# A change to a kernel

A Trainium2 kernel in raw Bass. Each change is traced through the code before it is run; then its result is given, and at the end why.

## The inputs

The reference program's inputs, by name, type and shape:

~~~text
x: float32 [1250, 768]
src: int32 [41250]
dst: int32 [41250]
L0_gnn_W: float32 [768, 768]
L0_gnn_b: float32 [768]
L1_gnn_W1: float32 [768, 1024]
L1_gnn_a_src1: float32 [4, 256]
L1_gnn_a_dst1: float32 [4, 256]
L1_gnn_b1: float32 [1024]
L1_gnn_g1: float32 [1024]
L1_gnn_be1: float32 [1024]
L1_gnn_Wr1: float32 [768, 1024]
L1_gnn_br1: float32 [1024]
L1_gnn_W2: float32 [1024, 768]
L1_gnn_a_src2: float32 [1, 768]
L1_gnn_a_dst2: float32 [1, 768]
L1_gnn_b2: float32 [768]
L1_gnn_g2: float32 [768]
L1_gnn_be2: float32 [768]
L1_gnn_Wr2: float32 [1024, 768]
L1_gnn_br2: float32 [768]
~~~

## The kernel

This version passes the check below. Parts that the changes do not touch are left out, as marked.

~~~python
from contextlib import ExitStack
import concourse.bass as bass
from concourse import mybir
P = 128
N = 1250
T = -(-N // P)
NP = T * P
LAST = N - (T - 1) * P
E = 41250
ET = -(-E // P)
D = 768
KD = D // P
H, HID = 4, 256
HC = H * HID
KH = HC // P
HS = HID + 2
XS = D + 2
WSCALE = 64.0
# ... lines 19 to 22 left out
WD = 16
NB = NP // WD
SUBS = P // WD
# ... lines 26 to 49 left out
C1 = 5
W1C = C1 * P
PSLOTS = 5
ESLOTS = 6
# ... lines 54 to 61 stand in the diff
EARLY = len(NORM_AT)
# ... lines 63 to 67 left out
HALVES = T // C1
E2SLOTS, F2SLOTS = 4, 2
AHEAD = 2
# ... lines 71 to 77 stand in the diff
    return banks_read(users[-1] // C1, users[-1] % C1 + 1) if users else 0
def banks_read(ch, n):
    return ch * 2 * C1 + n
# ... lines 81 to 83 left out
KB = 1024
def gnn_program(nc, x, src, dst, W0, b0, W1, a_src1, a_dst1, b1, g1, be1, Wr1, br1,
                W2, a_src2, a_dst2, b2, g2, be2, Wr2, br2, out):
    dt = mybir.dt
    f32, f16, bf16, i32, i16, u16 = dt.float32, dt.float16, dt.bfloat16, dt.int32, dt.int16, dt.uint16
# ... lines 89 to 91 left out
    with ExitStack() as ctx:
        def sem(name):
            return ctx.enter_context(nc.semaphore(name))
        ARENA = 207 * KB
        arena = ctx.enter_context(nc.sbuf_tensor("arena", [P, ARENA // 4], f32))
        psum = ctx.enter_context(nc.psum_tensor("psum", [P, 8 * 512], f32))
        def at(byte, shape, dtype, parts=P):
            n = 1
            for s in shape:
                n *= s
            size = n * bytes_of[dtype]
            assert byte % 4 == 0 and byte + size <= ARENA, (byte, shape)
            v = arena[0:parts, byte // 4:byte // 4 + -(-size // 4)]
            if dtype != f32:
                v = v.bitcast(dtype)
            v = v[:, 0:n]
            if len(shape) == 2:
                v = v.rearrange("p (a b) -> p a b", a=shape[0])
            elif len(shape) == 3:
                v = v.rearrange("p (a b c) -> p a b c", a=shape[0], b=shape[1])
            return v
        pos = 0
        def small(shape, dtype, parts=P):
            nonlocal pos
            v = at(pos, shape, dtype, parts)
            n = 1
            for s in shape:
                n *= s
            pos += -(-n * bytes_of[dtype] // 4) * 4
            return v
        ident = small([P], f32)
# ... lines 123 to 126 left out
        ones_h = small([2], f16)
        half = small([T], f32)
# ... lines 129 to 135 stand in the diff
        stats = small([2, 6], f32)
        mv = small([2], f32)
        veps = small([1], f32)
        rstd = small([1], f32)
# ... lines 140 to 150 left out
        uv = small([8, T], f32)
# ... lines 152 to 161 left out
        par_rows = at(4 * KB, [4, HC], f32)
        CT = at(20 * KB, [T, NP], u16)
        assert T * NP * 2 == 25 * KB
# ... lines 165 to 173 stand in the diff
        assert 4 * ETP + 4 * NB <= 16 * 10 * T + 8 * C1
        RING = G * (T * WD + P) * 2
        ring_key = [at(4 * KB + i * RING, [GP, T * WD, 2], f16) for i in range(KSLOTS)]
# ... lines 177 to 210 left out
        x1t_hi = at(95 * KB, [KD, NP], f16)
        x1t_lo = at(110 * KB, [KD, NP], f16)
# ... lines 213 to 216 left out
        xl = [xl_pairs[h // 2][:, h % 2] for h in range(H)]
        a_junk = at(180 * KB, [8, HID], bf16)
# ... lines 219 to 234 stand in the diff
        w2 = [w2_rows[:, k] for k in range(KH - 1)] + [w2_last]
        assert 45 * KB + (KH - 1) * W2_ROW <= 66 * KB + 64
# ... lines 237 to 271 left out
        p_deg, p_flag = bank(7, 2 * T), psum[0:1, 512 * 7 + 32:512 * 7 + 33]
        p_neg = [psum[:, 512 * i:512 * i + NP // 2].bitcast(f16) for i in (6, 0)]
# ... lines 274 to 279 stand in the diff
        p_row2 = [psum[:, 3072:3072 + W2C], psum[:, 0:W2C]]
# ... lines 281 to 287 stand in the diff
        uv_d = nc.dram_tensor("uv_scratch", [8 * NP], f32).ap()
# ... lines 289 to 303 stand in the diff
            ln2_var ln2_rstd r2_in0 r2_in1 r2_used out_ok out_dma
            par_b0 par_a1s par_a1d par_br1 par_b1 par_g1 par_be1 par_a2s par_a2d par_br2 par_b2 par_g2 par_be2
# ... lines 306 to 310 left out
            def steps_done(new=0):
                nonlocal here
                here += new
                return here + before
# ... lines 315 to 340 left out
        def _(sp):
# ... lines 342 to 348 left out
            def weights(i, ks=None):
                for k in ks if ks is not None else range(W_ROWS[i][1]):
                    q = W_FIRST[i] + k
                    slots = len(W_STAGE[i])
                    before = q - (slots if k >= slots else 6)
                    if before >= 0:
                        sp.wait_ge(S["w_hi"], before + 1)
                        sp.wait_ge(S["w_lo"], before + 1)
                    sp.dma_start(W_STAGE[i][k % slots], W_ROWS[i][0][k * P:(k + 1) * P, :]).then_inc(S[f"w_in{q % 6}"], 16)
# ... lines 358 to 382 left out
            for h in range(3):
                sp.dma_start(as_row[h], everywhere(as_d[h * NP:(h + 1) * NP])).then_inc(S[f"asr{h}"], 16)
            sp.wait_ge(S["w_lo"], W_FIRST[3])
            dot_row(0)
            dot_row(1)
            def rows(c, h):
                sp.wait_ge(S["uv_free"], c * H + h + 1)
# ... lines 390 to 397 stand in the diff
                    sp.wait_ge(S["uv_rows"], 1)
                    sp.dma_start(uv_d.rearrange("(r p) -> r p", p=P), rows_sb).then_inc(S["uv_dram"], 16)
# ... lines 400 to 417 stand in the diff
            residual(1)
# ... lines 419 to 423 left out
            sp.wait_ge(S["w2a_ok"], KH - 1)
            weights(3, [0])
            sp.wait_ge(S["w2a_ok"], KH)
            weights(3, [1])
            for name, row, slot in (("par_br2", br2, 3), ("par_be2", be2, 2)):
                sp.dma_start(par_rows[:, slot, 0:D], everywhere(row)).then_inc(S[name], 16)
            sp.dma_start(r_early, x1_d[0]).then_inc(S["xb_in0"], 16)
            rows(1, 1)
            rows(1, 2)
            weights(3, [2])
            rows(1, 3)
            residual(2)
            residual(3)
            weights(3, range(3, KH))
            sp.wait_ge(S["larger_ok"], 2 * H * T)
            weights(4, [0, 1])
            residual(4)
            weights(4, [2, 3])
            residual(5)
            residual(6)
            weights(4, [4, 5])
            residual(7)
            weights(4, [6, 7])
            residual(8)
            residual(9)
            def r2_store(t):
                sp.wait_ge(S["r2_sb"], t + 1)
                sp.dma_start(r2_d[t], r_early if t < AHEAD_R else r2_st[t % 2]).then_inc(S[f"r2_out{t % 2}"], 16)
# ... lines 452 to 458 stand in the diff
            sp.wait_ge(S["neg_out"], 16)
            sp.wait_ge(S["xl2_done"], T)
            for t in range(T):
                sp.dma_start(neg2[t], neg_d[:, t * NP:(t + 1) * NP]).then_inc(S[f"x_in{t}"], 16)
# ... lines 463 to 476 left out
            for m in range(2):
                cols = slice(m * D // 2, (m + 1) * D // 2)
# ... lines 479 to 482 left out
        def _(pool):
# ... lines 484 to 493 left out
            pool.memset(ident, 0.0).then_inc(S["ident_ok"], 1)
            pool.memset(ident_w, 0.0).then_inc(S["ident_ok"], 1)
            pool.wait_ge(S["ident_ok"], 2)
            for m, shift, width in ((ident, 0, P), (ident_w, SELF, SELF + T * WD)):
                pool.affine_select(out=m, in_=m, compare_op=ALU.not_equal, fill=1.0, base=shift,
                                   pattern=[[-1, width]], channel_multiplier=1).then_inc(S["ident_ok"], 1)
            pool.wait_ge(S["ident_ok"], 4)
            pool.tensor_scalar(less_h, ident_h, -1.0, None, ALU.mult).then_inc(S["iotas"], 1)
# ... lines 502 to 516 stand in the diff
            pool.wait_ge(S["dinv_ok"], 1)
            pool.tensor_tensor(dinv, deg, half, ALU.pow).then_inc(S["dinv_ok"], 1)
            pool.sem_inc(S["gcn_rstd"], 1)
            with pool.Fori(0, T) as t:
# ... lines 521 to 530 stand in the diff
            pool.wait_ge(S["w_lo"], W_FIRST[2])
            for pair in xl_pairs:
# ... lines 533 to 557 stand in the diff
                    pool.memset(xl2_hi[:, :, D:D + 2], 1.0).then_inc(S["xl2_ones"], 1)
            pool.wait_ge(S["h1_ok"], T)
            param("par_g2", g2, 1, D)
# ... lines 561 to 573 left out
        def _(pe):
            pe.wait_ge(S["ident_ok"], 4)
            pe.wait_ge(S["keys_prep"], 2)
            for g in range(EG):
# ... lines 578 to 593 stand in the diff
                    pe.wait_ge(S["h_read"], t - 1)
                else:
                    pe.wait_ge(S["ident_ok"], 4)
# ... lines 597 to 612 left out
            def product(o, lhs, rhs, t, kn, width, ks=None, begun=False):
                for k in ks or range(kn):
                    for n, part in enumerate(lhs):
                        for m, w in enumerate(rhs[:2 - n]):
                            for a in range(0, width, 512):
                                b = min(a + 512, width)
                                ins = pe.matmul(o[:, a:b], part[:, k, ds(t * P, P)], w[:, k, a:b],
                                                start=(not begun and k == 0 and n == 0 and m == 0), stop=(k == kn - 1 and n == 1))
                return ins
            NODE_PARTS = {"hh": (xt_hi, w0_hi), "lh": (xt_lo, w0_hi), "hl": (xt_hi, w0_lo)}
            def node_parts(t, k, names, counted=False):
                for name in names:
                    part, w = NODE_PARTS[name]
# ... lines 626 to 657 left out
            def count_block(b, counted):
# ... lines 659 to 663 left out
                t, row = b // SUBS, b % SUBS * WD
# ... lines 665 to 707 left out
            for q in range(T * KD - HELD, T * KD):
# ... lines 709 to 715 stand in the diff
            with pe.Fori(0, T // 2) as i:
# ... lines 717 to 735 left out
            pe.sem_inc(S["x1t_lo_ok"], 2)
            pe.sem_inc(S["xl_read"], 2)
# ... lines 738 to 743 left out
            for what, t, *k in X1_ORDER:
# ... lines 745 to 757 left out
                elif what == "part":
                    if k[0] == 0:
                        if t == 0:
                            pe.wait_ge(S["gcn_read"], T + 2)
                            pe.wait_ge(S["w_lo"], W_FIRST[2])
                        pe.wait_ge(S["x1t_lo_ok"], t + 3)
                        pe.wait_ge(S["xl_read"], t + 1)
# ... lines 765 to 767 left out
                elif t >= 2:
                    pe.wait_ge(S["x1t_lo_ok"], t + 3)
# ... lines 770 to 792 stand in the diff
                for k in ks:
                    for n, part in enumerate((h1t_hi[t], h1t_lo[t])):
                        for m, w in enumerate(rhs[:2 - n]):
# ... lines 796 to 799 left out
            def xl2_tile(t):
                pe.wait_ge(S["h1t_lo_ok"], t + 1)
                product2(p_x[X2_SLOT[t]], t, W2_WIDE, range(KH), XS).then_inc(S["xl2_done"], 1)
# ... lines 803 to 809 stand in the diff
            def attend1(n):
                ch, k = n // T, n % T
                pe.wait_ge(S["pf_ok"], n + 1)
# ... lines 813 to 820 stand in the diff
            for n in range(H * T):
                attend1(n)
            for n in range(H * T):
# ... lines 824 to 854 left out
            for t in range(AHEAD_R, T):
# ... lines 856 to 861 left out
                elif t in UV2_AT:
                    half = UV2_AT.index(t)
# ... lines 864 to 891 left out
        def _(act):
            def cast(out_, in_, signal, scale=1.0):
                act.activation(out_, in_, ACT.Copy, scale=scale).then_inc(signal, 1)
            def weights(i, ks=None):
                for k in ks if ks is not None else range(W_ROWS[i][1]):
                    q = W_FIRST[i] + k
                    act.wait_ge(S[f"w_in{q % 6}"], 16 * (q // 6 + 1))
                    cast(W_PARTS[i][0][k], W_STAGE[i][k % len(W_STAGE[i])], S["w_hi"], WSCALE)
# ... lines 900 to 927 left out
            for t in range(T):
# ... lines 929 to 931 left out
                act.activation(hs_hi[:, t, :], h_sb[:, t, :], ACT.Copy, scale=dinv[:, t:t + 1]).then_inc(S["hs_hi_ok"], 1)
            act.wait_ge(S["hs_lo_ok"], T)
            weights(1)
            for what, t, *_ in X1_ORDER:
                if what == "tr":
                    act.wait_ge(S["x1_tr"], t + 1)
                    cast(x1t_hi[:, :, t * P:(t + 1) * P], p_tr[t % 2].rearrange("p (k n) -> p k n", k=KD), S["x1t_hi_ok"])
                elif what == "xl":
# ... lines 940 to 958 stand in the diff
                    first = ATT_BANKS[ch][a]
                    act.activation(ssum[:, a:b], p_att[:, first:first + b - a, HID:HID + 1].rearrange("p j n -> p (j n)"), ACT.Copy)
                for j in range(C1):
                    cast(att[ch // H * C1 + j][:, ch % H * HID:(ch % H + 1) * HID], p_att[:, ATT_BANKS[ch][j], 0:HID], S["att_read"])
            def scale(ch):
                act.wait_ge(S["rsum_ok"], ch + 1)
                act.wait_ge(S["att_read"], banks_read(ch, C1))
                for j in range(C1):
                    part = att[ch // H * C1 + j][:, ch % H * HID:(ch % H + 1) * HID]
                    act.activation(part, part, ACT.Copy, scale=rsum[:, j:j + 1]).then_inc(S["att_read"], 1)
            def exps(n):
                ch, k, s = n // T, n % T, n % ESLOTS
                if k == EVICT_AT and ch:
                    evict(ch - 1)
                if k == SCALE_AT and ch:
                    scale(ch - 1)
                act.wait_ge(S["larger_ok"], n + 1)
# ... lines 976 to 982 stand in the diff
                if n in W2_AT:
                    k = W2_AT.index(n)
                    act.wait_ge(S["p_free"], (H + 1 + (k > 2) + (k == KH - 1)) * T)
                    weights(3, [k])
                    if k == KH - 1:
                        act.wait_ge(S["w2a_split"], 2)
# ... lines 989 to 1017 stand in the diff
            act.wait_ge(S["as2_rows"], 1)
            cast(as2_row[:, 0:1024], p_as2[0], S["asr2"])
            cast(as2_row[:, 1024:NP], p_as2[1], S["asr2"])
            def shift_rows(half):
                act.wait_ge(S["uv2_rows"], half + 1)
                for part, row in enumerate((u2_row, v2_row)):
                    cast(row[:, half * W2C:(half + 1) * W2C], p_row2[part], S["uvr2"])
            def exps2(n):
                half, k = n // T, n % T
# ... lines 1027 to 1052 left out
        def _(dve):
            steps_done, enter_loop, leave_loop = step_count()
            def weights(i, ks=None):
                for k in ks if ks is not None else range(W_ROWS[i][1]):
                    q = W_FIRST[i] + k
                    dve.wait_ge(S[f"w_in{q % 6}"], 16 * (q // 6 + 1))
                    dve.wait_ge(S["w_hi"], q + 1)
                    dve.scalar_tensor_tensor(W_PARTS[i][1][k], W_STAGE[i][k % len(W_STAGE[i])], WSCALE, W_PARTS[i][0][k],
                                             ALU.mult, ALU.subtract).then_inc(S["w_lo"], 1)
# ... lines 1062 to 1064 left out
            dve.tensor_reduce(tmm[:, 0, :], dst_f, axis=AX.X, op=ALU.min).then_inc(S["keys_prep"], 1)
            dve.tensor_reduce(tmm[:, 1, :], dst_f, axis=AX.X, op=ALU.max).then_inc(S["keys_prep"], 1)
# ... lines 1067 to 1070 left out
            dve.scalar_tensor_tensor(key_f, hi_i, float(KS), dst_f, ALU.mult, ALU.add).then_inc(S["keys_prep"], 1)
            dve.tensor_copy(lo_f, lo_i).then_inc(S["keys_prep"], 1)
# ... lines 1073 to 1076 left out
            dve.wait_ge(S["iotas"], 1)
# ... lines 1078 to 1084 stand in the diff
            dve.scalar_tensor_tensor(r_b, p_min, thr[:, 1:2], r_a, ALU.is_lt, ALU.mult).then_inc(S["dve"], 1)
            dve.wait_ge(S["dve"], steps_done(1))
            dve.scalar_tensor_tensor(r_c, r_b, -RANGE_BIG, t_io, ALU.mult, ALU.add).then_inc(S["dve"], 1)
            dve.wait_ge(S["dve"], steps_done(1))
            dve.scalar_tensor_tensor(r_d, t_io, 1.0, r_b, ALU.add, ALU.mult).then_inc(S["dve"], 1)
# ... lines 1090 to 1094 left out
            dve.tensor_scalar(span[:, 0:1], span[:, 0:1], RANGE_BIG, None, ALU.add).then_inc(S["dve"], 1)
            dve.wait_ge(S["dve"], steps_done(1))
            dve.tensor_scalar(span[:, 1:2], span[:, 1:2], 1.0, None, ALU.max).then_inc(S["dve"], 1)
            dve.wait_ge(S["dve"], steps_done(1))
# ... lines 1099 to 1110 stand in the diff
            dve.tensor_tensor(groups, end_t, first_t, ALU.subtract).then_inc(S["dve"], 1)
            dve.wait_ge(S["dve"], steps_done(1))
            dve.tensor_scalar(groups, groups, float(G - 1), float(G_INVERSE), ALU.add, ALU.mult).then_inc(S["dve"], 1)
# ... lines 1114 to 1117 left out
            dve.tensor_scalar(g_latest, groups, float(-G), float(ETP), ALU.mult, ALU.add).then_inc(S["dve"], 1)
# ... lines 1119 to 1130 left out
            def xt_low(t):
                dve.wait_ge(S["xt_hi_ok"], t + 1)
                cols = slice(t * P, (t + 1) * P)
# ... lines 1134 to 1153 left out
            def low_counts(t):
                dve.wait_ge(S["blk_free"], (t + 1) * SUBS)
                cols = slice(t * P, (t + 1) * P)
                dve.tensor_tensor(c_lo[:, t], CT[:, :, cols], c_hi[:, :, cols], ALU.subtract).then_inc(S["clo_ok"], 1)
# ... lines 1158 to 1166 left out
                    dve.tensor_scalar(key_s[(t + 1) % 2], key_s[t % 2], float(-P), None, ALU.add).then_inc(S["key_shift"], 1)
# ... lines 1168 to 1173 left out
            dve.wait_ge(S["deg_done"], T)
            dve.tensor_copy(deg_hi, p_deg[:, 0:T]).then_inc(S["dve"], 1)
            dve.wait_ge(S["dve"], steps_done(1))
            dve.tensor_tensor(deg, p_deg[:, T:2 * T], deg_hi, ALU.add).then_inc(S["dinv_ok"], 1)
            dve.wait_ge(S["dinv_ok"], 1)
            dve.tensor_scalar(zz[:, 0, :], deg, float(F16_EXACT), None, ALU.is_gt).then_inc(S["dve"], 1)
# ... lines 1180 to 1186 stand in the diff
                dve.scalar_tensor_tensor(hs_lo[:, t, :], h_sb[:, t, :], dinv[:, t:t + 1], hs_hi[:, t, :],
                                         ALU.mult, ALU.subtract).then_inc(S["hs_lo_ok"], 1)
            def moments(y, width, signal):
# ... lines 1190 to 1193 left out
                dve.bn_aggr(mv, stats.rearrange("p a b -> p (a b)")).then_inc(S["dve"], 1)
# ... lines 1195 to 1218 left out
                dve.tensor_scalar(neg[:, t, :], p_neg[t % 2], 0.0, NEG_BIG, ALU.is_equal, ALU.mult).then_inc(S["neg_ok"], 1)
# ... lines 1220 to 1235 left out
            def xl_evict(t):
                for i, pair in enumerate(xl_pairs):
                    cols = slice(2 * i * HID, 2 * (i + 1) * HID)
# ... lines 1239 to 1241 left out
            for what, t, *_ in X1_ORDER:
# ... lines 1243 to 1246 left out
                elif what == "xl":
# ... lines 1248 to 1254 left out
                    weights(2, WR1_AT.get(t, ()))
            dve.wait_ge(S["dve"], steps_done())
            dve.tensor_scalar(asd, asd_w, 1 / WSCALE, None, ALU.mult).then_inc(S["as_ok"], 1)
# ... lines 1258 to 1265 stand in the diff
                dve.wait_ge(S[f"w2a_in{k % 2}"], 16 * (k // 2 + 1))
# ... lines 1267 to 1308 left out
            def xl2_low(t):
                p = p_x[X2_SLOT[t]]
                dve.wait_ge(S["xl2_hi_ok"], t + 1)
                dve.tensor_scalar(asd[:, 0:2, t:t + 1].rearrange("p j a -> p (j a)"), p[:, D:XS], 1 / WSCALE, None, ALU.mult).then_inc(S["dve"], 1)
                steps_done(1)
                dve.scalar_tensor_tensor(xl2_lo[:, t, 0:D], p[:, 0:D], 1 / WSCALE, xl2_hi[:, t, 0:D],
                                         ALU.mult, ALU.subtract).then_inc(S["xl2_lo_ok"], 1)
# ... lines 1316 to 1320 left out
            def larger(n):
                ch, k, s = n // T, n % T, n % ESLOTS
# ... lines 1323 to 1331 left out
            def make_weights(n):
                ch, k, s = n // T, n % T, n % ESLOTS
# ... lines 1334 to 1340 left out
                dve.scalar_tensor_tensor(pf[n % PSLOTS], ee[s], 1.0, CT[:, k, ds(ch // H * W1C, W1C)],
                                         ALU.min, ALU.mult).then_inc(S["pf_ok"], 1)
            def norm_start(t):
# ... lines 1344 to 1362 stand in the diff
            for n in range(H * T):
                if n in DOT_AT:
# ... lines 1365 to 1375 stand in the diff
                    norm_start(NORM_AT[n])
                make_weights(H * T + n)
                if n in NORM_AT:
                    norm_end(NORM_AT[n])
            def xb_sum(t):
                xb = r_early if t < AHEAD_R else xb_ld[t % 2]
                dve.wait_ge(S[f"xb_in{t % 2}"], 16 * (t // 2 + 1))
                dve.tensor_tensor(xb, xb, par_rows[:, 3, 0:D], ALU.add).then_inc(S["dve"], 1)
                dve.wait_ge(S["dve"], steps_done(1))
            def r2_evict(t):
                dve.wait_ge(S["r2_done"], t + 1)
                if t >= 2:
# ... lines 1388 to 1437 stand in the diff
            xb_sum(2)
            xl2_low(9)
# ... lines 1440 to 1462 left out
            for n in range(HALVES * T):
                half, k, e = n // T, n % T, ee1[n % E2SLOTS]
# ... lines 1465 to 1491 left out
            def finish(first, end, n, read):
# ... lines 1493 to 1537 left out
                for j in js:
                    for m in range(2 if end == T else 1):
                        cols = slice(m * D // 2, (m + 1) * D // 2) if end == T else slice(0, D)
# ... lines 1541 to 1565 left out
~~~

## The check

Each version is built for the chip and then run in the instruction-level simulator with its race detector on. The run must end, and the outputs must be finite and agree with the reference within bounds. A version can fail by a data race, a semaphore race, a deadlock, NaN or inf, wrong values, a read of memory that it has not written, or a refusal by the build. The simulator fills memory that was never written with NaN and refuses most reads of bytes that still belong to an earlier tile.

## Change 1, to the kernel above

~~~diff
--- before.py
+++ after.py
@@ -54,8 +54,10 @@
 LEAD = 2
 EVICT_AT, SUMS_AT, SCALE_AT = 4, 5, 8
 NORM_AT = {9: 0, 18: 1}
-TR_AT = {11: 0, 20: 1}
-H1_AT = {19: 0, 29: 1}
+Z_AT = {13: 0, 22: 1}
+TR_AT = {12: 0, 21: 1}
+RELU_AT = {20: 0, 29: 1}
+H1_AT = {22: 0, 31: 1}
 W2_AT = (21, 23, 25, 28, 31, 33, 35, 38)
 DOT_AT = {12: 4, 20: 5, 28: 6, 36: 7}
 EARLY_DOTS = KH - len(DOT_AT)
@@ -71,7 +73,8 @@
 PAIRS = 3
 LAST_CUT = D + 1 - 512
 R2_AFTER = {1: 5, 4: 6, 7: 7, 10: 8, 13: 9}
-ATT_BANKS = [[(ch * C1 + j) % 8 for j in range(C1)] for ch in range(H)]
+R1_CUTS = (0, 512, 1024, N)
+ATT_BANKS = [[(5 + ch * C1 + j) % 8 for j in range(C1)] for ch in range(H)]
 ATT_BANKS += [[(4 + ch * C1 + j) % 6 for j in range(C1)] for ch in range(H)]
 def bank_reader(ch, j):
     users = [c * C1 + i for c in range(ch) for i in range(C1) if ATT_BANKS[c][i] == ATT_BANKS[ch][j]]
@@ -129,7 +132,6 @@
         flag_i = small([1], i32)
         over = small([1], f32)
         ones_f = small([1], f32)
-        not_first = small([1], f32)
         deg = small([T], f32)
         deg_hi = small([T], f32)
         dinv = small([T], f32)
@@ -165,9 +167,10 @@
         assert 4 * ETP <= 16 * 10 * T and pos >= late_pos + 16 * 10 * T
         less_h = at(125 * KB, [P], f16)
         tmm = at(125 * KB + 256, [2, EG], f32)
-        ones_row = at(206 * KB + 768, [P], f16, 2)
-        br1_parts = at(154 * KB, [HC], f16, 2)
-        br1_less = at(184 * KB, [HC // 2], f32, 2)
+        par_lines = at(154 * KB, [P], f32, 3 * KH)
+        par_cols = at(206 * KB + 768, [3 * KH], f32)
+        ln_scale = at(206 * KB + 768 + 96, [T], f32)
+        ln_bias = at(206 * KB + 768 + 96 + 4 * T, [T], f32)
         lo_s = at(late_pos, [2 * ETP], i16)
         key_s = [at(204 * KB + 4 * ETP * i, [2 * ETP], i16) for i in range(2)]
         packed = at(late_pos + 4 * ETP, [NB], i32, 1)
@@ -219,16 +222,16 @@
         wr1_hi = at(126 * KB, [KD, HC], f16)
         wr1_lo = at(138 * KB, [KD, HC], f16)
         wstr1 = [at(150 * KB, [HC], f32), at(65 * KB + 256, [HC], f32)]
-        as_row = [at(b * KB, [NP], f32) for b in (156, 161, 180)]
+        as_row = [at(b * KB, [NP], f32) for b in (156, 161, 181)]
         junk = [at(166 * KB + 2560 * i, [NP], bf16) for i in range(2)]
-        r_st = [at(172 * KB, [HC], f32), at(176 * KB, [HC], f32)]
+        r_st = [at(171 * KB, [N], f32), at(176 * KB, [N], f32)]
         pf = [at(66 * KB + 64 + 2560 * i, [W1C], f32) for i in range(PSLOTS)]
         ee = [at(79 * KB + 2560 * i, [W1C], f32) for i in range(ESLOTS)]
         att = [at((b + 4 * j) * KB, [HC], f32) for b in (95, 126) for j in range(C1)]
-        r_ld = [at(115 * KB, [HC], f32), at(119 * KB, [HC], f32)]
+        r_ld = [at(115 * KB, [KH, P], f32), at(119 * KB, [KH, P], f32)]
         h1t_hi = [at((b + 2 * j) * KB, [KH, P], f16) for b in (146, 95) for j in range(C1)]
         h1t_lo = [at((b + 2 * j) * KB, [KH, P], f16) for b in (156, 105) for j in range(C1)]
-        uv_row = [[at(b * KB + 2560 * i, [W1C], f32) for i in range(2)] for b in (180, 166)]
+        uv_row = [[at(b * KB + 2560 * i, [W1C], f32) for i in range(2)] for b in (181, 166)]
         W2_ROW = 2 * 2 * XS
         w2_rows = at(45 * KB, [KH - 1, 2, XS], f16)
         w2_last = at(186 * KB, [2, XS], f16)
@@ -274,6 +277,8 @@
         p_out = [psum[:, 1024 * i:1024 * i + D] for i in range(2)]
         p_tr = [psum[:, 3072:3072 + D], psum[:, 0:D]]
         p_rows = bank(1, P, 80)
+        p_cols = psum[:, 512 + P:512 + P + 3 * KH]
+        p_r1 = [[psum[:, 512 * b:512 * b + 512] for b in banks] for banks in ((6, 7, 0), (2, 3, 4))]
         p_x = [psum[:, 1024 + 1024 * i:2048 + 1024 * i] for i in range(2)]
         p_att = psum.rearrange("p (b n) -> p b n", b=8)
         p_h = psum[:, 512 * 6:512 * 8]
@@ -281,7 +286,7 @@
         p_as2 = [psum[:, 3072:4096], psum[:, 0:NP - 1024]]
         p_att2 = [psum[:, 2048 * i:2048 * i + 2048].rearrange("p (j n) -> p j n", j=C2) for i in range(2)]
         x1_d = nc.dram_tensor("x1_scratch", [T, P, D], f32).ap()
-        r1_d = nc.dram_tensor("r1_scratch", [T, P, HC], f32).ap()
+        r1_d = nc.dram_tensor("r1_scratch", [KH, P, N], f32).ap()
         r2_d = nc.dram_tensor("r2_scratch", [T, P, D], f32).ap()
         neg_d = nc.dram_tensor("neg_scratch", [P, T * NP], bf16).ap()
         as_d = nc.dram_tensor("as_scratch", [8 * NP], f32).ap()
@@ -289,15 +294,15 @@
         def everywhere(row):
             return row.rearrange("(a n) -> a n", a=1).to_broadcast([P, row.shape[0]])
         S = {n: sem(n) for n in """
-            pads src_in dst_in iotas ident_ok keys_prep keys_tr tile_rows ranges_f ranges_t ranges_i key_shift
+            pads src_in dst_in iotas ident_ok keys_prep set_up ranges_f ranges_i key_shift
             keys_ready0 keys_ready1 keys_ready2 keys_ready3 keys_free0 keys_free1 keys_free2 keys_free3 blk_done blk_free
             x_in0 x_in1 x_in2 x_in3 x_in4 x_in5 x_in6 x_in7 x_in8 x_in9 x_tr xt_hi_ok xt_lo_ok h_done h_read hs_hi_ok hs_lo_ok
-            w_in0 w_in1 w_in2 w_in3 w_in4 w_in5 w_hi w_lo clo_ok deg_done dinv_ok over_ok flag_done flag_ok
+            w_in0 w_in1 w_in2 w_in3 w_in4 w_in5 w_hi w_lo clo_ok deg_done dinv_ok over_ok flag_done
             neg_tr neg_ok gcn_done gcn_read gcn_var gcn_rstd x1_ok x1_out
             x1_tr x1t_hi_ok x1t_lo_ok as_ok as_tr as_rows as_dram asr0 asr1 max_ok
             xl_done xl_read xl_ones r1_done r1_read br1_ok r1_out0 r1_out1 neg_out
             uv_free uv_ok uv_tr uv_rows uv_dram uvr0 uvr1 ex_ok larger_ok pf_ok p_free rsum_ok att_read
-            ln_var ln_rstd h1_ok h1_tr h1t_hi_ok h1t_lo_ok r_in0 r_in1
+            ln_var ln_rstd ln_ready h1_ok h1_tr relu_ok h1_sum h1t_hi_ok h1t_lo_ok r_in0 r_in1
             w2a_in0 w2a_in1 w2a_ok w2a_split w2x_ok as2_ok as2_rows asr2
             xl2_done xl2_hi_ok xl2_lo_ok xl2_ones r2_done r2_sb r2_out0 r2_out1 xb_in0 xb_in1
             uv2_ok uv2_rows uvr2 ex2_ok g2_ok pf2_ok ph2_ok pl2_ok att2_done att2_read
@@ -390,8 +395,8 @@
                 for part in range(2):
                     sp.dma_start(uv_row[h % 2][part],
                                  everywhere(uv_d[(part * H + h) * NP + c * W1C:(part * H + h) * NP + (c + 1) * W1C])).then_inc(S[f"uvr{h % 2}"], 16)
-            for t in range(T):
-                if t == T - 2:
+            for t in range(KH):
+                if t == KH - 2:
                     sp.wait_ge(S["uv_ok"], 1)
                     dot_row(2)
                     dot_row(3)
@@ -400,18 +405,18 @@
                     sp.wait_ge(S["uv_dram"], 16)
                     rows(0, 0)
                     rows(0, 1)
-                if t == T // 2:
+                if t == KH // 2:
                     sp.wait_ge(S["max_ok"], 1)
                     sp.dma_start(as_row[0], everywhere(as_d[3 * NP:4 * NP])).then_inc(S["asr0"], 16)
                 sp.wait_ge(S["r1_read"], t + 1)
                 sp.dma_start(r1_d[t], r_st[t % 2]).then_inc(S[f"r1_out{t % 2}"], 16)
-            sp.wait_ge(S["r1_out0"], 16 * (T // 2))
-            sp.wait_ge(S["r1_out1"], 16 * (T // 2))
-            sp.wait_ge(S["uv_ok"], 1)
+            sp.wait_ge(S["r1_out0"], 16 * (KH // 2))
+            sp.wait_ge(S["r1_out1"], 16 * (KH // 2))
             def residual(t):
                 if t >= 2:
-                    sp.wait_ge(S["h1_ok"], t - 1)
-                sp.dma_start(r_ld[t % 2], r1_d[t]).then_inc(S[f"r_in{t % 2}"], 16)
+                    sp.wait_ge(S["h1_sum"], t - 1)
+                nodes = min(P, N - t * P)
+                sp.dma_start(r_ld[t % 2][:, :, 0:nodes], r1_d[:, :, t * P:t * P + nodes].rearrange("c p n -> p c n")).then_inc(S[f"r_in{t % 2}"], 16)
             dot_row(4)
             dot_row(5)
             residual(0)
@@ -452,7 +457,7 @@
             r2_store(0)
             sp.wait_ge(S["r2_out0"], 16)
             sp.dma_start(r_early, x1_d[1]).then_inc(S["xb_in1"], 16)
-            sp.wait_ge(S["h1_tr"], T)
+            sp.wait_ge(S["h1t_lo_ok"], C1 + 2)
             for t in (2, 3):
                 sp.dma_start(xb_ld[t % 2], x1_d[t]).then_inc(S[f"xb_in{t % 2}"], 16)
             r2_store(1)
@@ -502,15 +507,12 @@
             pool.memset(ones_h, 1.0).then_inc(S["iotas"], 1)
             pool.memset(ones_f, 1.0).then_inc(S["iotas"], 1)
             pool.memset(x_sb[:, T - 1, :], 0.0).then_inc(S["pads"], 1)
-            pool.memset(ones_row, 1.0).then_inc(S["br1_ok"], 1)
-            pool.tensor_scalar(not_first, ident[:, 0:1], -1.0, None, ALU.add).then_inc(S["br1_ok"], 1)
             pool.memset(half, -0.5).then_inc(S["half_ok"], 1)
             def param(name, row, slot, n=HC):
                 pool.dma_start(par_rows[:, slot, 0:n], everywhere(row)).then_inc(S[name], 16)
             flat = "h c -> (h c)"
             pool.wait_ge(S["blk_done"], NB)
             param("par_b0", b0, 2, D)
-            param("par_br1", br1, 3)
             param("par_a1s", a_src1.rearrange(flat), 0)
             param("par_a1d", a_dst1.rearrange(flat), 1)
             pool.wait_ge(S["half_ok"], 1)
@@ -521,10 +523,6 @@
                 pool.wait_ge(S["gcn_var"], t + 1)
                 pool.wait_ge(S["gcn_rstd"], t + 1)
                 pool.tensor_tensor(rstd, veps, half[:, 0:1], ALU.pow).then_inc(S["gcn_rstd"], 1)
-            pool.wait_ge(S["par_br1"], 16)
-            pool.wait_ge(S["br1_ok"], 2)
-            pool.tensor_scalar(par_rows[0:2, 3, :], par_rows[0:2, 3, :], WSCALE, None, ALU.mult).then_inc(S["br1_ok"], 1)
-            pool.wait_ge(S["br1_ok"], 3)
             pool.wait_ge(S["x1_ok"], T)
             param("par_b1", b1, 2)
             pool.wait_ge(S["neg_tr"], T)
@@ -533,25 +531,16 @@
                 pool.memset(pair[:, :, :, HID:HID + 2], 1.0).then_inc(S["xl_ones"], 1)
             pool.wait_ge(S["x1_tr"], T)
             pool.wait_ge(S["x1_out"], 16 * T)
-            pool.tensor_copy(br1_parts, par_rows[0:2, 3, :]).then_inc(S["br1_ok"], 1)
-            pool.wait_ge(S["br1_ok"], 4)
-            for i in range(2):
-                cols = slice(i * HC // 2, (i + 1) * HC // 2)
-                pool.tensor_scalar(br1_less, br1_parts[:, cols], not_first[0:2], None, ALU.mult).then_inc(S["br1_ok"], 1)
-                pool.wait_ge(S["br1_ok"], 5 + 2 * i)
-                pool.tensor_tensor(br1_parts[:, cols], br1_less, par_rows[0:2, 3, cols], ALU.add).then_inc(S["br1_ok"], 1)
-                pool.wait_ge(S["br1_ok"], 6 + 2 * i)
+            for i, (name, row) in enumerate((("par_br1", br1), ("par_g1", g1), ("par_be1", be1))):
+                pool.dma_start(par_lines[i * KH:(i + 1) * KH], row.rearrange("(c p) -> c p", p=P)).then_inc(S[name], 16)
             param("par_a2s", a_src2.rearrange(flat), 3, D)
             pool.wait_ge(S["xl_read"], T + 2)
             param("par_a2d", a_dst2.rearrange(flat), 2, D)
-            pool.wait_ge(S["as_rows"], 1)
-            param("par_g1", g1, 1)
-            param("par_be1", be1, 0)
             pool.sem_inc(S["ln_rstd"], 1)
             for t in range(T):
                 pool.wait_ge(S["ln_var"], t + 1)
                 pool.wait_ge(S["ln_rstd"], t + 1)
-                pool.tensor_tensor(rstd, veps, half[:, 0:1], ALU.pow).then_inc(S["ln_rstd"], 1)
+                pool.tensor_tensor(ln_scale[:, t:t + 1], veps, half[:, 0:1], ALU.pow).then_inc(S["ln_rstd"], 1)
                 if t == EARLY:
                     pool.wait_ge(S["p_free"], 2 * H * T)
                     pool.wait_ge(S["w_lo"], W_FIRST[4])
@@ -578,16 +567,16 @@
                 for m, o in enumerate((p_min, p_max)):
                     last = pe.matmul(o[:, g * P:(g + 1) * P], tmm[:, m, g:g + 1].to_broadcast([P, NB]), ident,
                                      start=True, stop=True)
-            last.then_inc(S["tile_rows"], 1)
+            last.then_inc(S["set_up"], 1)
             pe.wait_ge(S["keys_prep"], 4)
             for g in range(EG):
                 pe.transpose(p_key[:, g * P:(g + 1) * P], key_f[:, g, :], ident)
                 last = pe.transpose(p_lo3[:, g * P:(g + 1) * P], lo_f[:, g, :], ident)
-            last.then_inc(S["keys_tr"], 1)
+            last.then_inc(S["set_up"], 1)
             pe.wait_ge(S["ranges_f"], 1)
             for c in range(2):
                 last = pe.matmul(p_rng[:, c * NB:(c + 1) * NB], span[:, c:c + 1], ident[0:NB, 0:NB], start=True, stop=True)
-            last.then_inc(S["ranges_t"], 1)
+            last.then_inc(S["set_up"], 1)
             def transposes(t):
                 pe.wait_ge(S[f"x_in{t}"], 16)
                 if t >= 2:
@@ -709,7 +698,7 @@
                 project_nodes(q // KD, q % KD)
             pe.wait_ge(S["over_ok"], 1)
             pe.matmul(p_flag, over, ones_f, start=True, stop=True).then_inc(S["flag_done"], 1)
-            pe.wait_ge(S["flag_ok"], 1)
+            pe.wait_ge(S["over_ok"], 2)
             big = pe.alloc_register("big_counts")
             pe.reg_load(big, flag_i[0:1, 0:1])
             pe.sem_inc(S["gcn_read"], 2)
@@ -770,23 +759,31 @@
                     pe.wait_ge(S["xl_read"], t + 1)
                     product(p_x[t % 2], (x1t_hi, x1t_lo), (w1_hi, w1_lo), t, KD, HC).then_inc(S["xl_done"], 1)
             pe.wait_ge(S["w_lo"], W_FIRST[3])
-            pe.wait_ge(S["br1_ok"], 8)
-            for t in range(T):
-                o = p_x[t % 2]
-                if t < 2:
-                    pe.wait_ge(S["xl_read"], T + 1 + t)
-                else:
-                    pe.wait_ge(S["r1_read"], t - 1)
-                for a in (0, 512):
-                    pe.matmul(o[:, a:a + 512], ones_row, br1_parts[:, a:a + 512], start=True, stop=False)
-                product(o, (x1t_hi, x1t_lo), (wr1_hi, wr1_lo), t, KD, HC, range(KD // 2), True)
-                if t == 0:
+            pe.wait_ge(S["neg_ok"], T)
+            pe.wait_ge(S["x1t_lo_ok"], T + 2)
+            def r1_rows(c, ks):
+                for k in ks:
+                    for w, part in ((wr1_hi, x1t_hi), (wr1_hi, x1t_lo), (wr1_lo, x1t_hi)):
+                        for o, a, b in zip(p_r1[c % 2], R1_CUTS, R1_CUTS[1:]):
+                            last = pe.matmul(o[:, 0:b - a], w[:, k, c * P:(c + 1) * P], part[:, k, a:b],
+                                             start=(k == 0 and w is wr1_hi and part is x1t_hi), stop=(k == KD - 1 and w is wr1_lo))
+                return last
+            for c in range(KH):
+                if c == 1:
+                    pe.wait_ge(S["xl_read"], T + 2)
+                elif c >= 2:
+                    pe.wait_ge(S["r1_read"], c - 1)
+                if c == KH - 1:
+                    pe.wait_ge(S["uv_ok"], 1)
+                    pe.transpose(p_rows, uv.rearrange("p a t -> p (a t)"), ident).then_inc(S["uv_tr"], 1)
+                r1_rows(c, range(KD // 2))
+                if c == 0:
                     pe.wait_ge(S["as_ok"], 1)
                     pe.transpose(p_rows, asd.rearrange("p a t -> p (a t)"), ident).then_inc(S["as_tr"], 1)
-                elif t == T - 2:
-                    pe.wait_ge(S["uv_ok"], 1)
-                    pe.transpose(p_rows, uv.rearrange("p a t -> p (a t)"), ident).then_inc(S["uv_tr"], 1)
-                product(o, (x1t_hi, x1t_lo), (wr1_hi, wr1_lo), t, KD, HC, range(KD // 2, KD), True).then_inc(S["r1_done"], 1)
+                    for name in ("par_br1", "par_g1", "par_be1"):
+                        pe.wait_ge(S[name], 16)
+                    pe.transpose(p_cols, par_lines, ident[0:3 * KH, 0:3 * KH]).then_inc(S["as_tr"], 1)
+                r1_rows(c, range(KD // 2, KD)).then_inc(S["r1_done"], 1)
             pe.wait_ge(S["uv_rows"], 1)
             pe.wait_ge(S["xl_ones"], 2)
             def product2(o, t, rhs, ks=range(KH), width=D):
@@ -803,7 +800,7 @@
             def h1_transposes(t):
                 pe.wait_ge(S["h1_ok"], t + 1)
                 if t:
-                    pe.wait_ge(S["h1t_lo_ok"], t)
+                    pe.wait_ge(S["relu_ok"], t)
                 for k in range(KH):
                     last = pe.transpose(p_h[:, k * P:(k + 1) * P], att[t][:, k * P:(k + 1) * P], ident)
                 last.then_inc(S["h1_tr"], 1)
@@ -813,8 +810,10 @@
                 for j in range(C1):
                     if k == 0 and bank_reader(ch, j):
                         pe.wait_ge(S["att_read"], bank_reader(ch, j))
-                    elif ch == 0 and k == 0 and j in (2, 4):
-                        pe.wait_ge(S["r1_read"], T - 2 + j // 2)
+                    elif ch == 0 and k == 0 and j == 1:
+                        pe.wait_ge(S["r1_read"], KH - 1)
+                    if ch == 1 and k == 0 and j == 0:
+                        pe.wait_ge(S["r1_read"], KH)
                     last = pe.matmul(p_att[:, ATT_BANKS[ch][j], 0:HID + 1], pf[n % PSLOTS][:, j * P:(j + 1) * P],
                                      xl[ch % H][:, k, 0:HID + 1], start=(k == 0), stop=(k == T - 1))
                 last.then_inc(S["p_free"], 1)
@@ -940,19 +939,33 @@
                     weights(2, WR1_AT.get(t, ()))
             act.sem_inc(S["uv_free"], 2)
             def r1_evict(t):
+                if t == 0:
+                    act.wait_ge(S["br1_ok"], 1)
                 act.wait_ge(S["r1_done"], t + 1)
                 if t >= 2:
                     act.wait_ge(S[f"r1_out{t % 2}"], 16 * (t // 2))
-                cast(r_st[t % 2], p_x[t % 2], S["r1_read"], 1 / WSCALE)
+                for o, a, b in zip(p_r1[t % 2], R1_CUTS, R1_CUTS[1:]):
+                    last = act.activation(r_st[t % 2][:, a:b], o[:, 0:b - a], ACT.Identity, bias=par_cols[:, t:t + 1], scale=1 / WSCALE)
+                last.then_inc(S["r1_read"], 1)
             act.wait_ge(S["xl_done"], T)
-            for t in range(T - 1):
+            for t in range(KH - 1):
                 r1_evict(t)
             def xl2_high(t):
                 act.wait_ge(S["xl2_done"], t + 1)
                 cast(xl2_hi[:, t, 0:D], p_x[X2_SLOT[t]][:, 0:D], S["xl2_hi_ok"], 1 / WSCALE)
+            def normalise(t):
+                act.wait_ge(S["ln_ready"], t + 1)
+                act.activation(att[t], att[t], ACT.Identity, bias=ln_bias[:, t:t + 1], scale=ln_scale[:, t:t + 1]).then_inc(S["h1_ok"], 1)
+            def relu(t):
+                act.wait_ge(S["h1_tr"], t + 1)
+                for k in range(KH):
+                    cols = slice(k * P, (k + 1) * P)
+                    last = act.activation(att[t][:, cols], p_h[:, cols], ACT.Relu, bias=par_cols[:, 2 * KH + k:2 * KH + k + 1],
+                                          scale=par_cols[:, KH + k:KH + k + 1])
+                last.then_inc(S["relu_ok"], 1)
             def h1_high(t):
-                act.wait_ge(S["h1_tr"], t + 1)
-                cast(h1t_hi[t], p_h.rearrange("p (k n) -> p k n", k=KH), S["h1t_hi_ok"])
+                act.wait_ge(S["h1_sum"], t + 1)
+                cast(h1t_hi[t], att[t].rearrange("p (k n) -> p k n", k=KH), S["h1t_hi_ok"])
             def evict(ch):
                 act.wait_ge(S["p_free"], (ch + 1) * T)
                 for a, b in bank_runs(ch):
@@ -976,7 +989,7 @@
                 act.activation(ee[s], ee[s], ACT.Exp, bias=as_s[:, ch % H, k:k + 1]).then_inc(S["ex_ok"], 1)
             for n in range(LEAD):
                 exps(n)
-            r1_evict(T - 1)
+            r1_evict(KH - 1)
             for n in range(LEAD, H * T):
                 exps(n)
             for n in range(H * T):
@@ -989,29 +1002,49 @@
                         for m, part in enumerate((w2a_hi, w2a_lo)):
                             cast(w2_rows[:, :, m, D:XS], part[:, 0:KH - 1, :], S["w2x_ok"])
                             cast(w2_last[:, m, D:XS], part[:, KH - 1, :], S["w2x_ok"])
+                if n in Z_AT:
+                    normalise(Z_AT[n])
+                if n in RELU_AT:
+                    relu(RELU_AT[n])
                 if n in H1_AT:
                     h1_high(H1_AT[n])
                 exps(H * T + n)
+            normalise(2)
             evict(2 * H - 1)
+            scale(2 * H - 1)
+            relu(2)
+            normalise(3)
+            weights(4, [0, 1])
             h1_high(2)
-            scale(2 * H - 1)
-            weights(4, [0, 1])
             xl2_high(0)
+            relu(3)
+            normalise(4)
             h1_high(3)
             weights(4, [2, 3])
             xl2_high(1)
+            normalise(5)
+            xl2_high(2)
+            relu(4)
+            h1_high(4)
             weights(4, [4, 5])
-            xl2_high(2)
-            h1_high(4)
+            normalise(6)
+            xl2_high(3)
+            relu(5)
+            h1_high(5)
             weights(4, [6, 7])
-            xl2_high(3)
-            h1_high(5)
             xl2_high(4)
+            relu(6)
+            normalise(7)
             h1_high(6)
             xl2_high(5)
+            relu(7)
+            normalise(8)
             h1_high(7)
+            relu(8)
+            normalise(9)
             h1_high(8)
             xl2_high(6)
+            relu(9)
             h1_high(9)
             for t in range(7, T):
                 xl2_high(t)
@@ -1078,7 +1111,7 @@
             for j in range(1, SUBS):
                 dve.tensor_scalar(key_io[j], key_io[0], float(j * WD), None, ALU.add).then_inc(S["dve"], 1)
             steps_done(SUBS - 1)
-            dve.wait_ge(S["tile_rows"], 1)
+            dve.wait_ge(S["set_up"], 1)
             dve.wait_ge(S["iotas"], IOTAS)
             dve.tensor_scalar(r_a, p_max, thr[:, 0:1], None, ALU.is_ge).then_inc(S["dve"], 1)
             dve.wait_ge(S["dve"], steps_done(1))
@@ -1099,12 +1132,12 @@
             dve.tensor_scalar(endm1, span[:, 1:2], -1.0, None, ALU.add).then_inc(S["dve"], 1)
             dve.wait_ge(S["dve"], steps_done(1))
             dve.tensor_tensor(span[:, 0:1], span[:, 0:1], endm1, ALU.min).then_inc(S["ranges_f"], 1)
-            dve.wait_ge(S["keys_tr"], 1)
+            dve.wait_ge(S["set_up"], 2)
             for shift in range(2):
                 dve.tensor_copy(key_s[0][:, shift * ETP:(shift + 1) * ETP], p_key[:, shift:shift + ETP]).then_inc(S["dve"], 1)
                 dve.tensor_copy(lo_s[:, shift * ETP:(shift + 1) * ETP], p_lo3[:, shift:shift + ETP]).then_inc(S["dve"], 1)
             steps_done(4)
-            dve.wait_ge(S["ranges_t"], 1)
+            dve.wait_ge(S["set_up"], 3)
             dve.tensor_copy(range_t, p_rng).then_inc(S["dve"], 1)
             dve.wait_ge(S["dve"], steps_done(1))
             first_t, end_t = range_t[:, 0:NB], range_t[:, NB:2 * NB]
@@ -1180,7 +1213,7 @@
             dve.wait_ge(S["dve"], steps_done(1))
             dve.tensor_reduce(over, zz[:, 0, :], axis=AX.X, op=ALU.max).then_inc(S["over_ok"], 1)
             dve.wait_ge(S["flag_done"], 1)
-            dve.tensor_copy(flag_i[0:1], p_flag).then_inc(S["flag_ok"], 1)
+            dve.tensor_copy(flag_i[0:1], p_flag).then_inc(S["over_ok"], 1)
             dve.wait_ge(S["dinv_ok"], 2)
             for t in range(T):
                 dve.wait_ge(S["hs_hi_ok"], t + 1)
@@ -1258,8 +1291,9 @@
             dve.wait_ge(S["as_ok"], 1)
             dve.tensor_scalar(as_s, asd[:, 0:H, :], SLOPE, None, ALU.mult).then_inc(S["dve"], 1)
             dve.wait_ge(S["dve"], steps_done(1))
-            dve.wait_ge(S["as_tr"], 1)
+            dve.wait_ge(S["as_tr"], 2)
             dve.tensor_copy(rows_sb, p_rows).then_inc(S["as_rows"], 1)
+            dve.tensor_copy(par_cols, p_cols).then_inc(S["br1_ok"], 1)
             dve.tensor_scalar(asd[:, 0:H, :], asd[:, 0:H, :], 1 - SLOPE, None, ALU.mult).then_inc(S["dve"], 1)
             dve.wait_ge(S["dve"], steps_done(1))
             def w2_dot(k):
@@ -1344,19 +1378,17 @@
                 y = att[t]
                 dve.wait_ge(S["att_read"], banks_read(t // C1 * H + H - 1, C1 + t % C1 + 1))
                 moments(y, HC, S["ln_var"])
-                dve.scalar_tensor_tensor(y, y, mv[:, 0:1], par_rows[:, 1, :], ALU.subtract, ALU.mult).then_inc(S["dve"], 1)
-                steps_done(1)
             def norm_end(t):
-                y = att[t]
                 dve.wait_ge(S["ln_rstd"], t + 2)
-                dve.wait_ge(S["dve"], steps_done())
-                dve.scalar_tensor_tensor(y, y, rstd, par_rows[:, 0, :], ALU.mult, ALU.add).then_inc(S["dve"], 1)
-                dve.wait_ge(S["dve"], steps_done(1))
+                dve.scalar_tensor_tensor(ln_bias[:, t:t + 1], mv[:, 0:1], -1.0, ln_scale[:, t:t + 1], ALU.mult, ALU.mult).then_inc(S["ln_ready"], 1)
+            def h1_sum(t):
+                dve.wait_ge(S["relu_ok"], t + 1)
                 dve.wait_ge(S[f"r_in{t % 2}"], (t // 2 + 1) * 16)
-                dve.scalar_tensor_tensor(y, y, 0.0, r_ld[t % 2], ALU.max, ALU.add).then_inc(S["h1_ok"], 1)
+                y = att[t].rearrange("p (k n) -> p k n", k=KH)
+                dve.tensor_tensor(y, y, r_ld[t % 2], ALU.add).then_inc(S["h1_sum"], 1)
             def h1_low(t):
                 dve.wait_ge(S["h1t_hi_ok"], t + 1)
-                dve.tensor_tensor(h1t_lo[t], p_h.rearrange("p (k n) -> p k n", k=KH), h1t_hi[t], ALU.subtract).then_inc(S["h1t_lo_ok"], 1)
+                dve.tensor_tensor(h1t_lo[t], att[t].rearrange("p (k n) -> p k n", k=KH), h1t_hi[t], ALU.subtract).then_inc(S["h1t_lo_ok"], 1)
             dve.wait_ge(S["neg_out"], 16)
             for n in range(LEAD):
                 larger(n)
@@ -1365,11 +1397,11 @@
                     w2_dot(DOT_AT[n])
                 make_weights(n)
             w2_dots_split()
-            dve.wait_ge(S["par_g1"], 16)
-            dve.wait_ge(S["par_be1"], 16)
             for n in range(H * T):
                 if n - 1 in W2_AT:
                     weights(3, [W2_AT.index(n - 1)])
+                if n in RELU_AT:
+                    h1_sum(RELU_AT[n])
                 if n in H1_AT:
                     h1_low(H1_AT[n])
                 if n in NORM_AT:
@@ -1388,50 +1420,53 @@
                     dve.wait_ge(S[f"r2_out{t % 2}"], 16 * (t // 2))
                 to, xb = (r_early, r_early) if t < AHEAD_R else (r2_st[t % 2], xb_ld[t % 2])
                 dve.scalar_tensor_tensor(to, p_x[R2_SLOT[t]][:, 0:D], 1 / WSCALE, xb, ALU.mult, ALU.add).then_inc(S["r2_sb"], 1)
-            norm_start(2)
-            norm_end(2)
+            def norm(t):
+                norm_start(t)
+                norm_end(t)
+            norm(2)
             sums(2 * H - 1)
-            norm_start(3)
+            norm(3)
+            h1_sum(2)
+            norm(4)
+            weights(4, [0, 1])
             h1_low(2)
-            norm_end(3)
-            weights(4, [0, 1])
-            norm_start(4)
             xl2_low(0)
+            h1_sum(3)
+            norm(5)
             h1_low(3)
-            norm_end(4)
             weights(4, [2, 3])
-            norm_start(5)
             xl2_low(1)
-            norm_end(5)
+            xl2_low(2)
+            h1_sum(4)
+            norm(6)
+            h1_low(4)
             weights(4, [4, 5])
-            xl2_low(2)
-            h1_low(4)
-            norm_start(6)
+            xl2_low(3)
+            h1_sum(5)
+            norm(7)
+            h1_low(5)
             weights(4, [6, 7])
-            norm_end(6)
-            xl2_low(3)
-            h1_low(5)
+            xl2_low(4)
             dve.wait_ge(S["par_br2"], 16)
             dve.wait_ge(S["par_be2"], 16)
             dve.tensor_tensor(par_rows[:, 3, 0:D], par_rows[:, 3, 0:D], par_rows[:, 2, 0:D], ALU.add).then_inc(S["dve"], 1)
             steps_done(1)
-            norm_start(7)
-            xl2_low(4)
-            norm_end(7)
+            h1_sum(6)
             h1_low(6)
+            norm(8)
             dve.wait_ge(S["dve"], steps_done())
             xb_sum(0)
-            norm_start(8)
             r2_evict(0)
-            norm_end(8)
             xl2_low(5)
+            h1_sum(7)
             h1_low(7)
-            norm_start(9)
+            norm(9)
+            h1_sum(8)
             xb_sum(1)
-            norm_end(9)
+            h1_low(8)
             r2_evict(1)
-            h1_low(8)
             xl2_low(6)
+            h1_sum(9)
             h1_low(9)
             xl2_low(7)
             xl2_low(8)
~~~

### Trace

1. Hunks in order.
- Schedule constants: `NORM_AT` is kept at {9, 18}. New are `Z_AT` {13, 22} and `RELU_AT` {20, 29}; `TR_AT` becomes {12, 21} and `H1_AT` {22, 31}. `W2_AT` stays (21, 23, 25, 28, ...).
- `R1_CUTS` is added, and the first-half `ATT_BANKS` shifts by 5.
- `not_first`, `ones_row`, `br1_parts` and `br1_less` go. `par_lines` (154 KB) and `par_cols`, `ln_scale`, `ln_bias` (206 KB + 768 on) come.
- `as_row[2]` and `uv_row[0]` move to 181 KB; `r_st` is resized to N at 171 and 176 KB; `r_ld` becomes [KH, P].
- `p_cols` (bank 1) and `p_r1` (banks 6,7,0 and 2,3,4) are new; `r1_d` becomes [KH, P, N].
- Semaphores `set_up`, `ln_ready`, `relu_ok`, `h1_sum` are added; `flag_ok` and others are merged.
- SP: r1 stores run KH times; `residual` waits on `h1_sum`; an `h1_tr` wait becomes `h1t_lo_ok`.
- Pool: parameter lines and `ln_scale`. PE: `r1_rows`, `relu_ok` before later transposes, new bank waits. ACT: `r1_evict`, `normalise`, `relu`, `h1_high`. DVE: `par_cols`, `norm_end`, `h1_sum`, `h1_low` and a new tail order.

2. Bytes. `r_st[1]` takes 5000 B from 176 KB, ending near 180.9 KB; `uv_row[0]` and `as_row[2]` take 181 to 186 KB, and `w2_last` starts at 186 KB. `r_st[0]` starts at 171 KB, where `junk` ends. Does `r_st[1]` meet `a_junk` at 180 KB? The users of `a_junk` are left out; `r1_evict(1)` follows PE's `xl_read` wait for T + 2 and the c = 0 wait on `as_ok`. Nothing printed puts a later use there. `par_cols` through `ln_bias` end at 206 KB + 944, inside the 207 KB arena. The assertion on `ETP` keeps it to 330 (4·ETP + 320 ≤ 1640), so `key_s` ends by 204 KB + 2640 B, below 206 KB + 768.

3. Are the `r1_rows` operands legal? `wr1_hi[:, k, c*P:(c+1)*P]` is [128, 128]; the moving pieces are 512, 512 and 226 columns, each in its own bank. The Trainium skill's PSUM page states that one matmul output fits one bank and that `first_mm` clears a whole bank: each accumulation has one bank to itself, and the transposes in between go to bank 1. Start occurs once, at k = 0 with hi·hi. Nothing wrong here.

4. First use of those banks. c = 0 uses 6, 7, 0 after `neg_ok` T and `x1t_lo_ok` T + 2, which cover `p_neg` and `p_tr`. c = 1 uses 2, 3, 4 after `xl_read` T + 2. c ≥ 2 waits `r1_read` c − 1. Attention chunk 0 takes 5,6,7,0,1 and waits `r1_read` 7 at j = 1, which covers c = 6; chunk 1 takes 2,3,4,5,6 and waits `r1_read` 8, which covers c = 7.

5. `p_cols` and `p_rows` share bank 1. DVE waits `as_tr` 2 before it reads either. At c = 7 the `uv` transpose follows `uv_ok` and `r1_read` 6, and ACT's first evict waits `br1_ok`, which the `par_cols` copy raises. The accesses are ordered.

6. SP's store loop. At t = 6 it waits `uv_ok` and `uv_rows`. PE raises `uv_tr` at the start of c = 7, needing `r1_read` 6; ACT's evicts 0 to 5 need only stores 0 to 3, issued already. No cycle arises. The end counts, 16·4 on each of `r1_out0` and `r1_out1`, match eight stores.

7. Residual shape: for t = 9, nodes = 98, so columns 98 to 127 of `r_ld[1]` keep tile 7's finite values. They are written bytes, and the reload waits `h1_sum` 8, raised after tile 7 was summed.

8. Tile 0 in the second attention half. DVE at n = 9 runs `norm_start(0)` and then `norm_end(0)`, giving `ln_ready` 1. ACT at n = 13 runs `normalise(0)`, giving `h1_ok` 1. PE's tile 0 transposes are keyed to 12 and wait for it; ACT reaches 13 without needing attention steps past those already issued. ACT at n = 20 runs `relu(0)`; DVE at n = 20 runs `h1_sum(0)`, so `h1_sum` is 1. This tile flows.

9. Tile 1: `relu(1)` sits on ACT at n = 29 and `h1_sum(1)` on DVE at n = 29. Who needs `h1_sum` = 2 earlier? SP's `residual(t)` waits `S["h1_sum"], t - 1`, so `residual(3)` needs 2. SP's unchanged order is `rows(1, 3)`, `residual(2)`, `residual(3)`, `weights(3, range(3, KH))`. Row k = 3 of weight 3 is therefore not sent until `h1_sum` reaches 2.

10. Who needs row 3? ACT does `k = W2_AT.index(n)` and `weights(3, [k])`; W2_AT[3] is 28. That call executes `act.wait_ge(S[f"w_in{q % 6}"], 16 * (q // 6 + 1))` with q = W_FIRST[3] + 3. Each `w_in` semaphore gains 16 per row of its residue, so only row q's own DMA brings it to that count. No other printed SP call issues row 3; the earlier ones are [0], [1], [2].

11. Does another line raise `h1_sum` to 2 in time? Its only increment is in DVE's `h1_sum(t)`, whose first line is `dve.wait_ge(S["relu_ok"], t + 1)`. For t = 1 that needs `relu_ok` 2, raised by `relu(1)`, which ACT issues at n = 29, after its n = 28 body. ACT's stream is in order, so the blocked cast at n = 28 holds it back.

12. The cycle: ACT at n = 28 waits for row 3's DMA; SP waits in `residual(3)` for `h1_sum` 2; DVE's `h1_sum(1)` waits for `relu_ok` 2; ACT's `relu(1)` is behind the wait at n = 28. In the earlier version `residual(3)` waited `h1_ok` 2, which `norm_end(1)` raised at n = 18, before n = 28. Moving the release to n = 29 closes the loop.

13. Remaining places. The `set_up` merge counts 1, 2, 3 in PE order, each waited in turn on DVE. `over_ok` 1 and 2 both come from DVE, the second after `flag_done`. The Pool waits on `as_rows` go with parameter loads that no longer touch `par_rows`. The tail orders after the second loop are never reached.

14. Ranking: the cycle does not depend on timing, since every edge is a printed wait and the in-order streams of ACT and SP fix the rest. No data fault was established before it. The forecast is a hang in the second attention half, at the fourth W2 row.

Verdict before the run: it deadlocks (chance of passing: 3 in 100).

### Result

The version deadlocked.

~~~text
DeadlockException: Deadlock detected!
simulate(): machine quiescent with 42 timeline(s) still parked — deadlock:
  core 0 I-11090: parked on SemWait { wait: SyncWait { sync_type: semaphore, id: 184, ant_name: Some("ex_ok"), wait_mode: sem_ge_imm, wait_value: Some(69), wait_reg: None }, receive_overhead_ns: 7 }
  core 0 I-224: parked on SemWait { wait: SyncWait { sync_type: semaphore, id: 196, ant_name: Some("h1_sum"), wait_mode: sem_ge_imm, wait_value: Some(2), wait_reg: None }, receive_overhead_ns: 0 }
  core 0 I-430: parked on SemWait { wait: SyncWait { sync_type: semaphore, id: 190, ant_name: Some("ln_var"), wait_mode: sem_ge_imm, wait_value: Some(3), wait_reg: None }, receive_overhead_ns: 8 }
  core 0 I-4779: parked on SemWait { wait: SyncWait { sync_type: semaphore, id: 186, ant_name: Some("pf_ok"), wait_mode: sem_ge_imm, wait_value: Some(69), wait_reg: None }, receive_overhead_ns: 29 }
[cut]
~~~

## Trying a fix

Step 12 found this cycle. The message's `h1_sum` 2 is SP's wait in `residual(3)`; `ex_ok` and `pf_ok` 69 are DVE and PE at n = 28; `ln_var` 3 is Pool waiting for tile 2. Row 3 must be sent before `residual(3)`.

~~~diff
--- before.py
+++ after.py
@@ -439,6 +439,7 @@
             rows(1, 3)
             residual(2)
+            weights(3, [3])
             residual(3)
-            weights(3, range(3, KH))
+            weights(3, range(4, KH))
             sp.wait_ge(S["larger_ok"], 2 * H * T)
             weights(4, [0, 1])
~~~

Row 3 no longer depends on `h1_sum` 2, so ACT can pass n = 28 and run `relu(1)`; row 4 is first needed at n = 31, after that sum. Each row is still sent once, in order, behind its own slot waits. The printed tail order of `residual` and `weights(4)` closes no cycle. The risk is a fault in the tail, where PE's order and some buffers are left out. Chance of passing: 72 in 100.

The patched version failed with a semaphore race.

~~~text
SemaphoreRace: DVE (I-11329) waits for semaphore $218 xb_in1 >= 16, which can be met by SP (I-280) (incremented it to 16) and also by SP (I-283) (incremented it to 32): on hardware the wait may pass after either.
~~~

### A second try, on top of the first

The first fault is gone: the tail now runs and shows a second one. The message's DVE wait, `xb_in1` >= 16, is `xb_sum(1)`; SP's loads of `x1_d[1]` and `x1_d[3]` bring the count to 16 and 32. Before the change, SP waited for `h1_tr` T between them. That needs `h1_ok` T from `norm_end(9)`, which stood after `xb_sum(1)` on DVE. The change waits for `h1t_lo_ok` C1 + 2 = 7, raised by `h1_low(6)`, ahead of `xb_sum(1)`, so the second load follows neither DVE's wait nor the first load's completion. A repair has to order it. Waiting for T, raised by `h1_low(9)`, puts it after `xb_sum(1)` and also after every printed read of `att`. `xb_in0` is ordered already through `r2_sb` and `r2_out0`.

~~~diff
--- before.py
+++ after.py
@@ -459,5 +459,5 @@
             sp.wait_ge(S["r2_out0"], 16)
             sp.dma_start(r_early, x1_d[1]).then_inc(S["xb_in1"], 16)
-            sp.wait_ge(S["h1t_lo_ok"], C1 + 2)
+            sp.wait_ge(S["h1t_lo_ok"], T)
             for t in (2, 3):
                 sp.dma_start(xb_ld[t % 2], x1_d[t]).then_inc(S[f"xb_in{t % 2}"], 16)
~~~

`h1t_lo_ok` reaches 10 only after DVE has passed `xb_sum(1)`, so the increment to 32 can no longer meet its wait. SP has sent every `residual` and `weights(4)` row by then, and DVE needs the loads only at `xb_sum(2)`, after `h1_low(9)`, so no printed cycle forms. What is left is a third fault in the left-out PE tail or in buffer placement. Chance of passing: 82 in 100.

The patched version passed the check.

The pass confirms both orders together; the T wait was not run without the first patch, nor was the patched version run on a chip. The second patch cures the race with more order than the semaphore needs: `h1_low(8)` already follows `xb_sum(1)`, so a count of 9 would order the semaphore. Whether 7 or 9 would protect the bytes of `xb_ld` rests on left-out lines.

## Why change 1 failed

The rule for the hang comes from the code: an engine's in-order stream must not place a transfer behind a wait whose increment follows that transfer's consumer. Previously `norm_end(1)` at n = 18 released `residual(3)` through `h1_ok`, before row 3 was needed.

The rule for the race comes from how a wait for at least a count works: an increment that it does not count but that could help to meet it instead must be ordered after the wait, or after the increments that it does count. The old `h1_tr` wait supplied the first of these by way of DVE's own order.

A chip would hang too: the cycle consists of real semaphore waits, and the Trainium skill's page on debugging hangs lists unsatisfiable waits as a cause.

The trace in hindsight. The forecast was right for the version as changed. Steps 9 to 12 decided it, with the true cycle through row 3.

Step 12's edge from DVE's `h1_sum(1)` to `relu_ok` 2 is a true dependency, but it is not where DVE is parked: DVE stops one trip earlier, in `make_weights(68)`. The cycle holds either way.

Recounted and right: the 944-byte end in step 2, the banks in step 4, the 98 nodes in step 7, and n = 18 against n = 29.

Step 8 rested partly on PE's second loop, which is left out; the stop at 69 shows that tile 0 got through. Step 2's `a_junk` doubt rested on left-out users; the patched version leaves `a_junk` and `r_st` where they are and passed, so the check found no fault there.

The trace missed the second fault. Step 1 lists the `h1_tr` wait that becomes `h1t_lo_ok`, but no step asks what that wait ordered. Step 13 sets the tail aside because it is never reached, and the hang hid the race there.

To carry over. When a wait in an engine's in-order stream is moved to another semaphore, check both directions. If it is raised later, check that no transfer queued behind it is consumed by an engine before that engine, or one depending on it, can raise the new semaphore. If it is raised earlier, check that each increment behind it still comes after every wait that does not count it, or after the increments which that wait counts.
